# A change to a kernel

A Trainium2 kernel in raw Bass. Each change is traced through the code before it is run; then its result is given, and at the end why.

## The inputs

From the reference program:

~~~python
kernel_name = 'mk_seq_postln_d2_jaxref_r8_f1d74d'
~~~

The reference program's inputs, by name, type and shape:

~~~text
L0_attn_hidden_states: float32 [2, 2048, 128]
L0_attn_conv_w: float32 [128, 4]
L0_attn_Wq: float32 [128, 64]
L0_attn_Wk: float32 [128, 64]
L0_attn_Wv: float32 [128, 128]
L0_attn_Wb: float32 [128, 4]
L0_attn_Wg: float32 [128, 128]
L0_attn_norm_w: float32 [32]
L0_attn_Wo: float32 [128, 128]
L0_ffn_gate_w: float32 [128, 8]
L0_ffn_w1: float32 [8, 128, 512]
L0_ffn_b1: float32 [8, 512]
L0_ffn_w2: float32 [8, 512, 128]
L0_ffn_b2: float32 [8, 128]
L1_attn_wq_w: float32 [128, 128]
L1_attn_wq_b: float32 [128]
L1_attn_wk_w: float32 [128, 128]
L1_attn_wk_b: float32 [128]
L1_attn_wv_w: float32 [128, 128]
L1_attn_wv_b: float32 [128]
L1_attn_wo_w: float32 [128, 128]
L1_attn_wo_b: float32 [128]
L1_ffn_Wr: float32 [128, 8]
L1_ffn_br: float32 [8]
L1_ffn_W1: float32 [8, 128, 256]
L1_ffn_W3: float32 [8, 128, 256]
L1_ffn_W2: float32 [8, 256, 128]
~~~

## The kernel

This version passes the check below. Parts that the changes do not touch are left out, as marked.

~~~python
from contextlib import ExitStack
import concourse.bass as bass
from concourse import mybir
F32 = mybir.dt.float32
U32 = mybir.dt.uint32
I32 = mybir.dt.int32
ALU = mybir.AluOpType
ACT = mybir.ActivationFunctionType
AX = mybir.AxisListType
P = 128
B, L, D = 2, 2048, 128
BLOCKS = B * L // P
PER = BLOCKS // B
H, DK, DV = 4, 16, 32
# ... lines 15 to 17 left out
NC = P // CH
KC = 3
WID = 2 * QK + 2 * D + H
RW = DV + DK
E = 8
EPS = 1e-5
def spread(ap, n):
    return ap.unsqueeze(len(ap.shape)).broadcast_to([*ap.shape, n])
# ... lines 26 to 29 left out
def give_back(nc, but=()):
    with nc.Block() as block:
        @block.gpsimd
        def _(pool):
            nc.clear_and_free_semaphores([s for s in TAKEN if all(s is not b for b in but)])
    TAKEN[:] = but
# ... lines 36 to 41 left out
GROUPS = B * PER // 4
# ... lines 43 to 50 left out
    at = (g % B) * L + (g // B) * 512
# ... lines 52 to 64 left out
def stage_project(nc, io, sb):
    with ExitStack() as st:
        def tmp(name, shp):
            return st.enter_context(nc.sbuf_tensor(name, shp, F32))
        def sem(name):
            return take(nc, name)
        def bank(name, shp):
            return st.enter_context(nc.psum_tensor(name, shp, F32))
        x, vk, kq, kqT, gk, gateT, mb, ident = (sb[n] for n in ("r", "vk", "kq", "kqT", "gk", "gateT", "mb", "ident"))
# ... lines 74 to 87 left out
        x_in, w_in, cw_in = [sem(f"x_in{g}") for g in range(GROUPS)], sem("w_in"), sem("cw_in")
        const, masks = sem("p_const"), sem("p_masks")
# ... lines 90 to 99 left out
        with nc.Block() as block:
            @block.sync
            def _(sp):
                for g in range(2):
                    sp.dma_start(x[:, blocks_of(g)], x_dram[:, g % B, g // B]).then_inc(x_in[g], 16)
                sp.dma_start(cw[:, :], io["L0_conv_w"][:, :]).then_inc(cw_in, 16)
                for n, c in (("L0_Wk", 0), ("L0_Wq", QK), ("L0_Wb", QKW), ("L0_Wv", QKW + H), ("L0_Wg", QKW + H + D)):
                    sp.dma_start(wall[:, c:c + io[n].shape[1]], io[n][:, :]).then_inc(w_in, 16)
                for g in range(2, GROUPS):
                    sp.dma_start(x[:, blocks_of(g)], x_dram[:, g % B, g // B]).then_inc(x_in[g], 16)
                for g in range(GROUPS):
                    sp.wait_ge(a_done, g + 1)
                    sp.dma_start(a_dram[:, blocks_of(g)], a16[g % 2][:, :, :, :].rearrange("p n h c -> p n (h c)")).then_inc(stored[g % 2], 16)
                for i in range(2):
                    sp.wait_ge(stored[i], 16 * GROUPS // 2)
# ... lines 115 to 281 left out
            def _(dve):
                def convolve(g):
                    out, b, at = conv[g % 2][:, :], g % B, 512 * (g // B)
# ... lines 285 to 315 left out
                nc.vector.tensor_reduce(cau[:, :], cau4[:, :, :].rearrange("p c l -> p l c"), AX.X, ALU.add).then_inc(masks, 1)
                nc.vector.tensor_reduce(mask_s[:, :], sub8[:, :, :].rearrange("p c l -> p l c"), AX.X, ALU.add).then_inc(masks, 1)
                nc.vector.tensor_reduce(eye[:, :], ident[:, :].rearrange("p (c l) -> p l c", c=NC), AX.X, ALU.add).then_inc(masks, 1)
                dve.wait_ge(masks, 3)
                dve.wait_ge(cw_in, 16)
                convolve(0)
                for g in range(GROUPS + 2):
# ... lines 323 to 326 left out
                    if g < GROUPS:
                        normalise(g)
# ... lines 329 to 334 stand in the diff
        def tmp(name, shp):
# ... lines 336 to 341 stand in the diff
        a_turned = sem("a_turned")
        a_in, t_set, step, turned, stored, back = (sem(n) for n in ("a_in", "t_set", "i_step", "turned", "i_stored", "i_back"))
        a_view, t_view = (t[:, :, :, :, :].rearrange("p s h i j -> p (s h) i j") for t in (A2, T))
        by_head = [A[:, s].rearrange("p i h j -> p h i j") for s in range(SU)]
        with nc.Block() as block:
# ... lines 347 to 367 stand in the diff
            def _(dve):
                dve.wait_ge(a_in, 16)
# ... lines 370 to 372 left out
                for m in range(SUB - 1):
# ... lines 374 to 378 left out
                    nc.vector.tensor_tensor(pr, a_view[:, :, m + 1:, m:m + 1].broadcast_to(shape),
                                            t_view[:, :, m:m + 1, 0:cols].broadcast_to(shape), ALU.mult).then_inc(step, 1)
                    dve.wait_ge(step, 2 * m + 1)
# ... lines 382 to 387 stand in the diff
            return st.enter_context(nc.sbuf_tensor(name, shp, F32))
        def sem(name):
            return take(nc, name)
        def bank(name, shp):
            return st.enter_context(nc.psum_tensor(name, shp, F32))
# ... lines 393 to 399 left out
        S = tmp("S", [P, NC, B, DV])
        psY, psZ = bank("d_psY", [P, B * H, RW]), bank("d_psZ", [P, B * H, RW])
        psC, psS, psO = bank("d_psC", [P, NC, 512]), bank("d_psS", [P, B, DV]), bank("d_psO", [P, B, P])
        vk_in, kq_in, gk_in, y_ps, y_sb, z_ps, z_sb, w_ps, uw_done, c_ps, on_done, mt_done, qe_done, s_ps, s_sb, o_ps, o_done, const = (
# ... lines 404 to 415 left out
            def _(sp):
                for t in range(PER):
                    if t:
                        sp.wait_ge(y_ps, t)
                    sp.dma_start(vk_now[:, :, :].rearrange("p h c -> p (h c)"), vk[:, t].rearrange("p b h c -> p (b h c)")).then_inc(vk_in, 16)
                    if t:
                        sp.wait_ge(z_ps, t)
                    sp.dma_start(gk_now[:, :, :].rearrange("p h c -> p (h c)"), gk[:, t].rearrange("p b h c -> p (b h c)")).then_inc(gk_in, 16)
                    if t:
                        sp.wait_ge(c_ps, t)
                    sp.dma_start(kq_now[:, :, :].rearrange("p h c -> p (h c)"), kq[:, t].rearrange("p b h c -> p (b h c)")).then_inc(kq_in, 16)
                sp.wait_ge(kq_in, 16 * PER)
            @block.gpsimd
            def _(pool):
                pool.memset(S[:, 0], 0.0).then_inc(const, 1)
                pool.memset(mt[:, :, :, :], 0.0).then_inc(const, 1)
                pool.memset(uw[:, :], 0.0).then_inc(const, 1)
                for t in range(PER):
                    for i, used in ((0, y_ps), (1, w_ps)):
                        if t:
                            pool.wait_ge(used, t)
                        for b in range(B):
                            n = t + b * PER
                            ins = pool.tensor_tensor(tb[i][:, b], tinv[:, n].rearrange("p (h i) -> p h i", h=H).unsqueeze(2).broadcast_to([P, H, 2, SUB]),
                                                     spread(mb[:, n], SUB), ALU.mult)
                        ins.then_inc(expanded[i], 1)
# ... lines 442 to 524 left out
            def _(act):
                for t in range(PER):
                    act.wait_ge(y_ps, t + 1)
                    if t:
                        act.wait_ge(uw_done, t)
                    act.activation(wide(y0), psY[:, :, :], ACT.Copy).then_inc(y_sb, 1)
                    act.wait_ge(z_ps, t + 1)
                    act.activation(wide(zz), psZ[:, :, :], ACT.Copy, scale=mask_s[:, 1:2]).then_inc(z_sb, 1)
                    act.wait_ge(c_ps, t + 1)
                    if t >= 2:
                        act.wait_ge(s_sb, NC * (t - 1) + 1)
                        act.wait_ge(o_done, t)
                    act.activation(on[t % 2][:, :, :, :], psC[:, :, 0:B * P].rearrange("p c (b l) -> p c b l", b=B)[:, :, :, RW:RW + 2 * CH], ACT.Copy)\
                        .then_inc(on_done, 1)
# ... lines 539 to 581 left out
        def tmp(name, shp):
            return st.enter_context(nc.sbuf_tensor(name, shp, F32))
        def sem(name):
            return take(nc, name)
        def bank(name, shp):
            return st.enter_context(nc.psum_tensor(name, shp, F32))
        oT, gateT, r, ident, ones_h = (sb[n] for n in ("oT", "gateT", "r", "ident", "ones_h"))
        wo, wn, nw = tmp("c_wo", [H * DV, D]), tmp("c_wn", [H * DV, D]), tmp("c_nw", [P, 1])
# ... lines 590 to 593 left out
        psB, psO = [bank(f"c_psB{i}", [P, 512]) for i in range(2)], [bank(f"c_psO{i}", [P, 4, D]) for i in range(2)]
        o_in, router_set, squared, m_ps, m_sb, guess, root, spread_ps, gated, scaled, o_ps, r_done, wn_done = (sem(f"c_{n}") for n in (
            "o_in", "router_set", "squared", "m_ps", "m_sb", "guess", "root", "spread_ps", "gated", "scaled", "o_ps", "r_done", "wn_done"))
# ... lines 597 to 618 left out
            def _(act):
                def widen(g):
                    act.wait_ge(root, NEWTON * g + NEWTON)
                    if g >= 2:
                        act.wait_ge(spread_ps, g - 1)
                    act.activation(wide[g % 2][:, :, :, :], spread(rs[:, blocks_of(g), :], DV), ACT.Copy).then_inc(widened, 1)
                for g in range(GROUPS):
                    if g >= 2:
                        act.wait_ge(m_ps, g - 1)
                    act.activation(sq[g % 2][:, :], channels(o_flat, g), ACT.Square).then_inc(squared, 1)
                    if g:
                        widen(g - 1)
                widen(GROUPS - 1)
# ... lines 632 to 711 left out
def stage_norm(nc, io, sb, tag, router=None, router_in=None, routed=None, pending=()):
    ways, outs = routed if routed is not None else (0, None)
    with ExitStack() as st:
        def tmp(name, shp):
            return st.enter_context(nc.sbuf_tensor(f"{tag}_{name}", shp, F32))
        def sem(name):
            return take(nc, f"{tag}_{name}")
        def sems(name):
            return [sem(f"{name}{b}") for b in range(B)]
        r, x, xT, ident = sb["r"], sb["x"], sb.get("xT"), sb["ident"]
# ... lines 722 to 727 left out
        step_done, rooted, n_done, copied, t_ps, t_sb, t_out, l_ps, l_done, sent = (sems(n) for n in (
            "step", "rooted", "n_done", "copied", "t_ps", "t_sb", "t_out", "l_ps", "l_done", "sent"))
# ... lines 730 to 732 left out
        if router is not None:
            xs = [tmp(f"xs{b}", [P, 4, P]) for b in range(B)]
            psT = [st.enter_context(nc.psum_tensor(f"{tag}_psT{b}", [P, 512], F32)) for b in range(B)]
# ... lines 736 to 816 left out
                def _(pool):
                    for t in range(PER // 4):
                        for b in range(B):
                            if t:
                                pool.wait_ge(summed[b], ways * t)
                            for k in range(4):
                                for w in range(ways):
                                    n = 4 * t + b * PER + k
                                    at = sb["slot"][w][:, n:n + 1]
                                    pool.indirect_dma_start(out=y[b][:, 4 * w + k], out_offset=None, in_=outs,
                                                            in_offset=bass.IndirectOffsetOnAxis(ap=at, axis=0)).then_inc(got[b], 16)
            if router is None:
                @block.sync
                def _(sp):
                    out = io["out"].rearrange("b (t k p) d -> p b t k d", p=P, k=4)
                    with sp.Fori(0, PER // 4) as t:
                        for b in range(B):
                            sp.wait_ge(n_done[b], t + 1)
                            sp.dma_start(out[:, b, bass.ds(t, 1)].rearrange("p a k d -> p (a k) d"), xn[b][:, :, :])\
                                .then_inc(sent[b], 16)
                    for b in range(B):
                        sp.wait_ge(sent[b], 16 * (PER // 4))
            else:
                @block.sync
                def _(sp):
                    for signal, total in pending:
                        sp.wait_ge(signal, total)
# ... lines 844 to 881 left out
def stage_single(nc, io, sb, tag, w_in, wa, wb, b2):
    F = io["L0_ffn_w1"].shape[2]
    NF = F // P
    PACK = 8
    WORDS = -(-TILES // PACK)
# ... lines 887 to 889 left out
    with ExitStack() as st:
        def tmp(name, shp, dt=F32):
            return st.enter_context(nc.sbuf_tensor(f"{tag}_{name}", shp, dt))
        def sem(name):
            return take(nc, f"{tag}_{name}")
        def bank(name, shp):
            return st.enter_context(nc.psum_tensor(f"{tag}_{name}", shp, F32))
        lg, xe, ident, slot_of = sb["logits"], sb["xe"], sb["ident"], sb["slot"]
# ... lines 898 to 900 left out
        before, ones = tmp("before", [P, P], F16), tmp("ones", [P, P], F16)
        tri = tmp("tri", [BLOCKS, BLOCKS + 1])
# ... lines 903 to 922 left out
        psX, psR, psC = bank("psX", [P, 512]), bank("psR", [P, 512]), bank("psC", [P, 512])
        const, step, exped, weighed, selected, counted, upto_done, placed, hot, found, decoded, numbered, packed, read, stored = (sem(n) for n in (
            "const", "step", "exped", "weighed", "selected", "counted", "upto_done", "placed", "hot", "found", "decoded", "numbered", "packed",
            "read", "stored"))
# ... lines 927 to 934 left out
        def expert(eng, g):
            at = eng.value_load(words[0:1, g // PACK:g // PACK + 1], min_val=0, max_val=2 ** 24 - 1) if g % PACK == 0 else expert.word[eng]
# ... lines 937 to 941 left out
        with nc.Block() as block:
# ... lines 943 to 963 left out
            def _(pool):
# ... lines 965 to 967 left out
                pool.iota(code[:, :], pattern=[[P, BLOCKS]], base=-B * L // 2, channel_multiplier=1, allow_small_or_imprecise_dtypes=True)
                pool.iota(tile_no[:, :], pattern=[[0, 1]], base=0, channel_multiplier=1, allow_small_or_imprecise_dtypes=True)
# ... lines 970 to 972 left out
                pool.memset(tri[:, :], 1.0)
# ... lines 974 to 976 left out
                pool.affine_select(out=before[:, :], in_=before[:, :], compare_op=ALU.is_ge, fill=0.0, base=-1, pattern=[[1, P]],
                                   channel_multiplier=-1)
                pool.affine_select(out=tri[:, :], in_=tri[:, :], compare_op=ALU.is_ge, fill=0.0, base=-1, pattern=[[1, BLOCKS + 1]],
                                   channel_multiplier=-1).then_inc(const, 1)
                for j in range(PACK):
# ... lines 982 to 987 stand in the diff
                    if g < TILES:
                        if g >= ROWS:
# ... lines 990 to 992 left out
                    if g >= BACK:
                        n = g - BACK
                        pool.wait_ge(rooted, next(m for m, b in enumerate(batches) if n in b) + 1)
# ... lines 996 to 999 left out
            def _(pe):
                pe.wait_ge(b1_in, 16)
                nc.tensor.transpose(psY[0][:, 0:E * NF], b1_rows[:, :], ident[0:E * NF, 0:E * NF]).then_inc(b1_ps, 1)
# ... lines 1003 to 1078 left out
            def _(dve):
# ... lines 1080 to 1139 left out
                dve.wait_ge(w_in, 16 * 3)
                dve.wait_ge(read, 1)
                for g in range(TILES):
                    add(g)
# ... lines 1144 to 1151 stand in the diff
    with ExitStack() as st:
        def tmp(name, shp):
            return st.enter_context(nc.sbuf_tensor(f"l_{name}", shp, F32))
        def sem(name):
            return take(nc, f"l_{name}")
# ... lines 1157 to 1181 stand in the diff
        a_ps, a_sb, d_ps, d_sb, s_sb, q_half, o_ps, o_sb, y_ps, z_done, stat, var, rooted, inv, shifted, xn_done, t_ps, t_sb, l_ps, l_sb = (sem(n) for n in (
            "a_ps", "a_sb", "d_ps", "d_sb", "s_sb", "q_half", "o_ps", "o_sb", "y_ps", "z_done", "stat", "var", "rooted", "inv", "shifted", "xn_done",
            "t_ps", "t_sb", "l_ps", "l_sb"))
        def flat(ap):
            return ap.rearrange("p a d -> p (a d)")
        def xe_of(g):
            return xe[:, blocks_of(g), 0:D]
        def state_of(g, c):
            at = g // B % 2
            if c == 0:
                return S[:, g % B, 1 - at, 3, 1]
            return S[:, g % B, at, (c - 1) // 2, (c - 1) % 2]
        def half(ch):
            return slice(ch * C, (ch + 1) * C)
# ... lines 1196 to 1209 stand in the diff
                    for n in range(blocks_of(g).start, blocks_of(g).stop):
                        pool.indirect_dma_start(out=xe[:, n, 0:D], out_offset=None, in_=io["outs0"],
                                                in_offset=bass.IndirectOffsetOnAxis(ap=slot[:, n:n + 1], axis=0)).then_inc(row_in[g], 16)
                def mask_q(g):
                    pool.wait_ge(q_sb, g + 1)
                    if g >= 2:
                        pool.wait_ge(a_ps, UNITS * (g - 1))
                    for j in range(NJ // 2):
                        pool.tensor_scalar(qm[g % 2][:, :, j], qT[g % 3][:, :, :], of_j[:, j:j + 1], None, ALU.mult).then_inc(qm_done, 1)
                def add_bias(g):
                    pool.wait_ge(row_in[g], 64)
# ... lines 1221 to 1244 stand in the diff
                    pe.wait_ge(row_in[g], 64)
                    if g:
                        pe.wait_ge(v_sb, g)
                    for k in range(4):
                        mm = nc.tensor.transpose(psR[0][:, k], xe[:, blocks_of(g).start + k, 0:D], ident[:, :])
                    mm.then_inc(x_ps, 1)
                def queries(g):
                    pe.wait_ge(x_sb, g + 1)
                    nc.tensor.matmul(flat(psR[0][:, :, :]), wT[:, 0], flat(xT[:, :, :]), start=True, stop=True).then_inc(q_ps, 1)
                def keys(g):
                    pe.wait_ge(q_half, g + 1)
                    nc.tensor.matmul(flat(psR[0][:, :, :]), wT[:, 1], flat(xT[:, :, :]), start=True, stop=True).then_inc(k_ps, 1)
# ... lines 1257 to 1270 left out
                def scores(g, pair):
                    n = 2 * g + pair
                    if pair == 0:
                        pe.wait_ge(qm_done, NJ // 2 * (g + 1))
                        pe.wait_ge(q_half, g + 1)
                        pe.wait_ge(k_sb, g + 1)
                    if n:
                        pe.wait_ge(a_sb, R * n)
                    for k in range(2):
                        for r in range(R):
                            for ch in range(2):
                                c = 4 * pair + 2 * k + ch
                                mm = nc.tensor.matmul(psA[r][half(ch), k], kT[g % 2][quad(r), 2 * pair + k, half(ch)],
                                                      qm[g % 2][quad(r), c].rearrange("p j l -> p (j l)"), start=True, stop=True)
                            if k:
                                mm.then_inc(a_ps, 1)
# ... lines 1287 to 1319 stand in the diff
                    if g:
                        pe.wait_ge(l_sb, g)
                    for k in range(4):
                        mm = nc.tensor.matmul(psR[1][:, k], oT[:, k].rearrange("p c l -> p (c l)"), wT[:, 3], start=True, stop=True)
# ... lines 1324 to 1345 stand in the diff
                values(0)
                for g in range(G + 2):
                    now, ahead, back, far = g < G, g + 1 < G, 1 <= g <= G, g >= 2
                    if now:
# ... lines 1350 to 1373 stand in the diff
            @block.scalar
            def _(act):
                def copy_x(g):
                    act.wait_ge(x_ps, g + 1)
                    act.activation(flat(xT[:, :, :]), flat(psR[0][:, :, :]), ACT.Copy).then_inc(x_sb, 1)
                def copy_q(g):
                    act.wait_ge(q_ps, g + 1)
                    if g >= 3:
                        act.wait_ge(qm_done, NJ // 2 * (g - 2))
                        act.wait_ge(o_ps, 2 * (g - 2))
                    act.activation(qT[g % 3][:, :, :].rearrange("p c l -> p (c l)"), flat(psR[0][:, :, :]), ACT.Identity, bias=b_q[:, 0:1]).then_inc(q_sb, 1)
                    if g >= 2:
                        act.wait_ge(a_ps, UNITS * (g - 1))
# ... lines 1387 to 1393 left out
                def copy_kt(g):
                    act.wait_ge(kt_ps, g + 1)
                    act.activation(flat(kt[g % 2][:, :, :]), flat(psR[1][:, :, :]), ACT.Copy).then_inc(kt_sb, 1)
                def copy_out(g):
                    act.wait_ge(o_ps, 2 * g + 2)
                    act.activation(oT[:, :, :, :].rearrange("p k c l -> p c k l"), psO[:, :, 0:4 * C].rearrange("p c (k l) -> p c k l", k=4),
                                   ACT.Copy).then_inc(o_sb, 1)
# ... lines 1401 to 1406 left out
                    for k in range(4):
                        act.activation(xe[:, blocks_of(g).start + k, 0:D], z[:, k], ACT.Identity, scale=rstd[:, k:k + 1], bias=shift[:, k:k + 1]).then_inc(xn_done, 1)
# ... lines 1409 to 1420 stand in the diff
                    if g + 1 < G:
                        copy_x(g + 1)
                    if g >= 2:
                        normalise(g - 2)
                    if 1 <= g <= G:
                        copy_out(g - 1)
                    if g + 1 < G:
# ... lines 1428 to 1430 left out
                    if g + 1 < G:
                        copy_k(g + 1)
                        copy_kt(g + 1)
                    if 1 <= g <= G:
                        root(g - 1)
            @block.vector
            def _(dve):
                v = nc.vector
                def mask_scores(g, pair):
                    n = R * (2 * g + pair)
                    if g:
                        dve.wait_ge(o_ps, 2 * g + pair - 1)
                    for r in range(R):
                        dve.wait_ge(a_ps, n + r + 1)
                        v.tensor_tensor(A[pair][:, r].rearrange("p k j l -> p (k j) l"), psA[r][:, :, :].rearrange("p k (j l) -> p (k j) l", l=C),
# ... lines 1446 to 1452 stand in the diff
                    for k in range(4):
                        if k:
                            dve.wait_ge(s_sb, 4 * g + k)
                        else:
                            dve.wait_ge(d_sb, g + 1)
                        v.tensor_tensor(S[:, g % B, g // B % 2, k], dS[:, k], state_of(g, 2 * k).unsqueeze(1).broadcast_to([P, 2, NJ * DH]),
                                        ALU.add).then_inc(s_sb, 1)
                def copy_v(g):
                    dve.wait_ge(v_ps, g + 1)
                    v.tensor_tensor(vw[g % 2][:, :, 1:NH + 1, 0:DH], psR[0][:, :, :].rearrange("p k (h d) -> p k h d", d=DH),
                                    b_v[:, :].rearrange("p (h d) -> p h d", d=DH).unsqueeze(1).broadcast_to([P, 4, NH, DH]), ALU.add).then_inc(v_sb, 1)
# ... lines 1464 to 1479 left out
                def invert_root(g):
                    dve.wait_ge(rooted, g + 1)
                    v.reciprocal(rstd[:, :], sd[:, :]).then_inc(inv, 1)
                    dve.wait_ge(inv, g + 1)
                    v.scalar_tensor_tensor(shift[:, :], mv[:, :, 0], -1.0, rstd[:, :], ALU.mult, ALU.mult).then_inc(shifted, 1)
# ... lines 1485 to 1508 stand in the diff
                        copy_logits(g - 2)
                    if 1 <= g <= G:
                        residual(g - 1)
                    if g + 1 < G:
                        copy_v(g + 1)
def stage_pairs(nc, io, sb, tag, v_in, wac, wb):
    F = io["L1_ffn_W1"].shape[2]
    NF = F // P
    WORDS = -(-2 * GR // 4)
# ... lines 1518 to 1520 left out
    with ExitStack() as st:
        def tmp(name, shp, dt=F32):
            return st.enter_context(nc.sbuf_tensor(f"{tag}_{name}", shp, dt))
        def sem(name):
            return take(nc, f"{tag}_{name}")
        def bank(name, shp):
            return st.enter_context(nc.psum_tensor(f"{tag}_{name}", shp, F32))
        lg, xe, ident = sb["logits"], sb["xe"], sb["ident"]
# ... lines 1529 to 1534 left out
        lo, hi, pair = tmp("lo", [P, BLOCKS]), tmp("hi", [P, BLOCKS]), tmp("pair", [P, BLOCKS])
        pair_no = tmp("pair_no", [P, PAIRS])
        sel = tmp("sel", [P, BLOCKS, PAIRS], F16)
        before, ones = tmp("before", [P, P], F16), tmp("ones", [P, P], F16)
        tri = tmp("tri", [BLOCKS, BLOCKS + 1])
# ... lines 1540 to 1560 left out
        psX, psT, psY, psR = bank("psX", [P, 512]), bank("psT", [P, 2 * NF, P]), bank("psY", [P, 2, D]), bank("psR", [P, 512])
        const, b_in, step, exped, recip, w_step, weighed, selected, counted, upto_done, placed = (sem(n) for n in (
            "const", "b_in", "step", "exped", "recip", "w_step", "weighed", "selected", "counted", "upto_done", "placed"))
# ... lines 1564 to 1566 left out
        x_ps, x_sb, h_ps, silu, h_done, t_ps, t_sb, y_ps, z_step, z_done, root, shifted, n_done, sent = (sem(n) for n in (
# ... lines 1568 to 1573 left out
        def experts(eng, g):
            at = eng.value_load(words[0:1, g // 2:g // 2 + 1], min_val=0, max_val=2 ** 24 - 1) if g % 2 == 0 else experts.word[eng]
# ... lines 1576 to 1638 left out
                def gather(g):
                    if g >= ROWS:
                        pool.wait_ge(z_done, g - ROWS + 1)
                    pool.indirect_dma_start(out=row[g % ROWS][:, :], out_offset=None, in_=x_dram,
                                            in_offset=bass.IndirectOffsetOnAxis(ap=read_at[:, g:g + 1], axis=0)).then_inc(row_in[g % ROWS], 16)
# ... lines 1644 to 1890 left out
def build(nc, io):
    TAKEN.clear()
    io["a_dram"] = nc.dram_tensor("a_dram", [B * L, H * SUB], F32, kind="Internal").ap()
    io["t_dram"] = nc.dram_tensor("t_dram", [B * L, H * SUB], F32, kind="Internal").ap()
    with ExitStack() as ctx:
        def keep(name, shp):
            return ctx.enter_context(nc.sbuf_tensor(name, shp, F32))
        sb = {"ident": keep("ident", [P, P]), "r": keep("r", [P, BLOCKS, D])}
# ... lines 1899 to 1904 stand in the diff
                return steps.enter_context(nc.sbuf_tensor(name, shp, F32))
            sb["vk"], sb["kq"], sb["gk"] = step("vk", [P, PER, B, H, RW]), step("kq", [P, PER, B, H, RW]), step("gk", [P, PER, B, H, CH])
# ... lines 1907 to 1913 left out
        w = {"wa": keep("wa", [D, E, F0]), "wb": keep("wb", [P, E * (F0 // P), D]), "b2": keep("b2", [P, E, D])}
        v = {"wac": keep("wac", [D, E, 2 * F1]), "wb": keep("vb", [P, E * (F1 // P), D])}
        router = [keep(f"router{i}", [D, P]) for i in range(2)]
        w_in, v_in, router_in = (take(nc, n) for n in ("m_w_in", "m_v_in", "router_in"))
        stage_close_delta(nc, io, sb, w, v, router, w_in, v_in, router_in)
        give_back(nc, (w_in, v_in, router_in))
        sb["xe"], sb["logits"] = keep("xe", [P, BLOCKS, XW]), keep("logits", [P, BLOCKS, E])
# ... lines 1921 to 1929 stand in the diff
    import numpy as _np
    import concourse.bacc as _bacc
    from concourse.bass_utils import run_bass_kernel_spmd as _run
    nc = _bacc.Bacc("TRN2", target_bir_lowering=False, num_devices=1)
    arrays, io = {}, {}
    for name in _INS:
# ... lines 1936 to 1938 left out
        io[short] = nc.dram_tensor(f"in_{name}", a.shape, mybir.dt.from_np(a.dtype), kind="ExternalInput").ap()
    io["out"] = nc.dram_tensor("out_0", (B, L, D), F32, kind="ExternalOutput").ap()
# ... lines 1941 to 1943 left out
~~~

## The check

Each version is built for the chip and then run in the instruction-level simulator with its race detector on. The run must end, and the outputs must be finite and agree with the reference within bounds. A version can fail by a data race, a semaphore race, a deadlock, NaN or inf, wrong values, a read of memory that it has not written, or a refusal by the build. The simulator fills memory that was never written with NaN and refuses most reads of bytes that still belong to an earlier tile.

## Change 1, to the kernel above

~~~diff
--- before.py
+++ after.py
@@ -329,6 +329,8 @@
                     if g >= 2:
                         mask_scores(g - 2, 0)
                         mask_scores(g - 2, 1)
+NH, LC = 16, 64
+DH = D // NH
 def stage_invert(nc, io, sb):
     SU = CH // SUB
     with ExitStack() as st:
@@ -336,6 +338,11 @@
             return st.enter_context(nc.sbuf_tensor(name, shp, F32))
         def sem(name):
             return take(nc, name)
+        w_raw, of_head, tri2 = tmp("l_w_raw", [D, 4, D]), tmp("l_of_head", [P, NH]), tmp("l_tri2", [P, 2, LC])
+        l_in, l_const, l_masks, l_ps = sem("l_in"), sem("l_const"), sem("l_masks"), sem("l_ps")
+        psW = st.enter_context(nc.psum_tensor("l_psW", [P, 4, P], F32))
+        wT, b_q, b_k, b_v, b_o, tri, of_j, of_jd, b_qj, S = (sb["l_" + n] for n in (
+            "wT", "b_q", "b_k", "b_v", "b_o", "tri", "of_j", "of_jd", "b_qj", "S"))
         A, T, TT = tmp("i_A", [P, SU, SUB, H, SUB]), tmp("i_T", [P, SU, H, SUB, SUB]), tmp("i_TT", [P, SU, SUB, H, SUB])
         A2 = tmp("i_A2", [P, SU, H, SUB, SUB])
         prod = tmp("i_prod", [P, SU * H * 64])
@@ -347,21 +354,44 @@
             @block.sync
             def _(sp):
                 sp.dma_start(A[:, :, :, :, :].rearrange("p s i h j -> p (s i h j)"), io["a_dram"].rearrange("(p i) c -> p (i c)", i=CH)).then_inc(a_in, 16)
+                for i, n in enumerate(("wq", "wk", "wv", "wo")):
+                    sp.dma_start(w_raw[:, i], io[f"L1_{n}_w"][:, :]).then_inc(l_in, 16)
+                sp.dma_start(b_q[:, :], io["L1_wq_b"].rearrange("(n a) -> n a", a=1)).then_inc(l_in, 16)
+                sp.dma_start(b_k[:, :], io["L1_wk_b"].rearrange("(n a) -> n a", a=1)).then_inc(l_in, 16)
+                sp.dma_start(b_v[:, :], io["L1_wv_b"].rearrange("(a e) -> a e", a=1).broadcast_to([P, D])).then_inc(l_in, 16)
+                sp.dma_start(b_o[:, :], io["L1_wo_b"].rearrange("(a e) -> a e", a=1).broadcast_to([P, D])).then_inc(l_in, 16)
                 t_out = io["t_dram"].rearrange("(p s j) c -> p s (j c)", s=SU, j=SUB)
                 sp.wait_ge(turned, SU)
                 sp.dma_start(t_out, TT[:, :, :, :, :].rearrange("p s j h i -> p s (j h i)")).then_inc(stored, 16)
                 sp.wait_ge(stored, 16)
                 sp.dma_start(sb["tinv"][:, :, :], io["t_dram"].rearrange("(n p) c -> p n c", p=P)).then_inc(back, 16)
                 sp.wait_ge(back, 16)
+                sp.wait_ge(l_in, 16 * 8)
             @block.gpsimd
             def _(pool):
                 pool.memset(T[:, :, :, :, :], 0.0).then_inc(t_set, 1)
                 pool.wait_ge(t_set, 1)
                 pool.memset(T[:, :, :, :, :].rearrange("p s h i j -> p (s h) (i j)")[:, :, 0:SUB * SUB:SUB + 1], 1.0).then_inc(t_set, 1)
+                pool.memset(tri2[:, :, :], 1.0).then_inc(l_const, 1)
+                pool.memset(of_head[:, :], 1.0).then_inc(l_const, 1)
+                for ap, base, pattern, mult, at in ((tri2[:, :, :], 0, [[-LC, 2], [0, LC]], 1, 2), (of_head[:, :], 0, [[-DH, NH]], 1, 2),
+                                                    (tri2[:, :, :], 0, [[LC, 2], [1, LC]], -1, 3), (of_head[:, :], DH - 1, [[DH, NH]], -1, 4)):
+                    pool.wait_ge(l_const, at)
+                    pool.affine_select(out=ap, in_=ap, compare_op=ALU.is_ge, fill=0.0, base=base, pattern=pattern,
+                                       channel_multiplier=mult).then_inc(l_const, 1)
+                pool.memset(S[:, :, 1, 3, 1], 0.0)
+            @block.tensor
+            def _(pe):
+                pe.wait_ge(l_in, 16 * 8)
+                for i in range(4):
+                    mm = nc.tensor.transpose(psW[:, i], w_raw[:, i], sb["ident"][:, :])
+                mm.then_inc(l_ps, 1)
             @block.scalar
             def _(act):
                 act.wait_ge(a_in, 16)
                 act.activation(A2[:, 0], by_head[0], ACT.Copy).then_inc(a_turned, 1)
+                act.wait_ge(l_ps, 1)
+                act.activation(wT[:, :, :].rearrange("p a d -> p (a d)"), psW[:, :, :].rearrange("p a d -> p (a d)"), ACT.Copy)
                 act.wait_ge(step, 2 * (SUB - 1))
                 act.activation(TT[:, 0], T[:, 0].rearrange("p h i j -> p j h i"), ACT.Copy).then_inc(turned, 1)
             @block.vector
@@ -382,6 +412,13 @@
                     nc.vector.tensor_tensor(t_view[:, :, m + 1:, 0:cols], t_view[:, :, m + 1:, 0:cols], pr, ALU.subtract).then_inc(step, 1)
                 dve.wait_ge(step, 2 * (SUB - 1))
                 nc.vector.tensor_copy(TT[:, 1], T[:, 1].rearrange("p h i j -> p j h i")).then_inc(turned, 1)
+                dve.wait_ge(l_const, 6)
+                nc.vector.tensor_reduce(tri[:, :], tri2[:, :, :].rearrange("p c l -> p l c"), AX.X, ALU.add)
+                nc.vector.tensor_reduce(of_j[:, :], of_head[:, :].rearrange("p (r j) -> p j r", j=4), AX.X, ALU.add).then_inc(l_masks, 1)
+                dve.wait_ge(l_masks, 1)
+                dve.wait_ge(l_in, 16 * 8)
+                nc.vector.tensor_copy(of_jd[:, :].rearrange("p (j d) -> p j d", d=DH), spread(of_j[:, :], DH))
+                nc.vector.tensor_scalar(b_qj[:, :], of_j[:, :], b_q[:, 0:1], None, ALU.mult)
 def stage_delta(nc, io, sb):
     with ExitStack() as st:
         def tmp(name, shp):
@@ -982,6 +1019,8 @@
                     pool.wait_ge(const, 2 + j)
                     pool.affine_select(out=pack[:, :], in_=pack[:, :], compare_op=ALU.not_equal, fill=float(E ** j), base=-j,
                                        pattern=[[-PACK, WORDS]], channel_multiplier=1).then_inc(const, 1)
+                for vw in sb["l_vw"]:
+                    pool.memset(vw[:, :, :, :], 0.0)
                 pool.wait_ge(decoded, 1)
                 pool.wait_ge(stored, 16)
                 for g in range(TILES + BACK):
@@ -1144,8 +1183,7 @@
                     if g + 1 in cuts:
                         roots(cuts.index(g + 1) - 1)
 def stage_attend(nc, io, sb, router):
-    NH, C = 16, 64
-    DH, R = D // NH, 4
+    C, R = LC, 4
     NJ = NH // R
     UNITS = 2 * R
     G = GROUPS
@@ -1157,25 +1195,21 @@
         def bank(name, shp):
             return st.enter_context(nc.psum_tensor(f"l_{name}", shp, F32))
         xe, ident, slot, logits = sb["xe"], sb["ident"], sb["slot"], sb["logits"]
-        w_raw, wT = tmp("w_raw", [D, 4, D]), tmp("wT", [D, 4, D])
-        b_q, b_k, b_v, b_o = tmp("b_q", [D, 1]), tmp("b_k", [D, 1]), tmp("b_v", [P, D]), tmp("b_o", [P, D])
-        tri2, tri, of_head, of_j, b_qj, of_jd = tmp("tri2", [P, 2, C]), tmp("tri", [P, C]), tmp("of_head", [P, NH]), tmp("of_j", [P, NJ]), tmp("b_qj", [P, NJ]), tmp("of_jd", [P, NJ * DH])
+        wT, b_q, b_k, b_v, b_o, tri, of_j, of_jd, b_qj, vw, S = (sb["l_" + n] for n in (
+            "wT", "b_q", "b_k", "b_v", "b_o", "tri", "of_j", "of_jd", "b_qj", "vw", "S"))
         xT, xs, z, oT = tmp("xT", [D, 4, P]), tmp("xs", [D, 4, P]), tmp("z", [P, 4, D]), tmp("oT", [D, 4, 2, C])
         qT = [tmp(f"qT{i}", [D, 8, C]) for i in range(3)]
         rooms = [sb["spare"][:, i * 4 * 512:(i + 1) * 4 * 512] for i in range(4)]
         qm = [t.rearrange("p (c j l) -> p c j l", c=8, j=NJ) for t in rooms[0:2]]
         kT = [tmp(f"kT{i}", [D, 4, P]) for i in range(2)]
         kt = [tmp(f"kt{i}", [P, 4, D]) for i in range(2)]
-        vw = [tmp(f"vw{i}", [P, 4, NH + 1, 4 * DH]) for i in range(2)]
         A = [t.rearrange("p (r k j l) -> p r k j l", r=R, k=2, j=NJ) for t in rooms[2:4]]
-        S, dS = tmp("S", [P, B, 2, 4, 2, NJ * DH]), tmp("dS", [P, 4, 2, NJ * DH])
+        dS = tmp("dS", [P, 4, 2, NJ * DH])
         stats, mv, ve, sd, rstd, shift = (tmp(n, shp) for n, shp in (("stats", [P, 4, 6]), ("mv", [P, 4, 2]), ("ve", [P, 4]), ("sd", [P, 4]),
                                                                      ("rstd", [P, 4]), ("shift", [P, 4])))
         psA = [bank(f"psA{r}", [P, 2, NJ * C]) for r in range(R)]
         psO = bank("psO", [P, 2, 512])
         psR = [bank(f"psR{i}", [P, 4, P]) for i in range(2)]
-        const, masks, w_in, bq_in, bk_in, bv_in, bo_in, w_ps, w_sb = (sem(n) for n in (
-            "const", "masks", "w_in", "bq_in", "bk_in", "bv_in", "bo_in", "w_ps", "w_sb"))
         row_in = [sem(f"row_in{g}") for g in range(G)]
         x_ps, x_sb, xb_done, q_ps, q_sb, qm_done, k_ps, k_sb, kt_ps, kt_sb, v_ps, v_sb = (sem(n) for n in (
             "x_ps", "x_sb", "xb_done", "q_ps", "q_sb", "qm_done", "k_ps", "k_sb", "kt_ps", "kt_sb", "v_ps", "v_sb"))
@@ -1196,14 +1230,6 @@
         def quad(r):
             return slice(32 * r, 32 * r + 32)
         with nc.Block() as block:
-            @block.sync
-            def _(sp):
-                for i, n in enumerate(("wq", "wk", "wv", "wo")):
-                    sp.dma_start(w_raw[:, i], io[f"L1_{n}_w"][:, :]).then_inc(w_in, 16)
-                sp.dma_start(b_q[:, :], io["L1_wq_b"].rearrange("(n a) -> n a", a=1)).then_inc(bq_in, 16)
-                sp.dma_start(b_k[:, :], io["L1_wk_b"].rearrange("(n a) -> n a", a=1)).then_inc(bk_in, 16)
-                sp.dma_start(b_v[:, :], io["L1_wv_b"].rearrange("(a e) -> a e", a=1).broadcast_to([P, D])).then_inc(bv_in, 16)
-                sp.dma_start(b_o[:, :], io["L1_wo_b"].rearrange("(a e) -> a e", a=1).broadcast_to([P, D])).then_inc(bo_in, 16)
             @block.gpsimd
             def _(pool):
                 def gather(g):
@@ -1221,24 +1247,14 @@
                     pool.wait_ge(x_ps, g + 1)
                     pool.tensor_tensor(xe_of(g), xe_of(g), b_o[:, :].unsqueeze(1).broadcast_to([P, 4, D]), ALU.add).then_inc(xb_done, 1)
                 gather(0)
-                pool.memset(tri2[:, :, :], 1.0).then_inc(const, 1)
-                pool.memset(of_head[:, :], 1.0).then_inc(const, 1)
-                for ap, base, pattern, mult, at in ((tri2[:, :, :], 0, [[-C, 2], [0, C]], 1, 2), (of_head[:, :], 0, [[-DH, NH]], 1, 2),
-                                                    (tri2[:, :, :], 0, [[C, 2], [1, C]], -1, 3), (of_head[:, :], DH - 1, [[DH, NH]], -1, 4)):
-                    pool.wait_ge(const, at)
-                    pool.affine_select(out=ap, in_=ap, compare_op=ALU.is_ge, fill=0.0, base=base, pattern=pattern,
-                                       channel_multiplier=mult).then_inc(const, 1)
-                for i in range(2):
-                    pool.memset(vw[i][:, :, :, :], 0.0).then_inc(const, 1)
-                pool.memset(S[:, :, 1, 3, 1], 0.0).then_inc(const, 1)
                 gather(1)
-                pool.wait_ge(masks, 2)
-                pool.wait_ge(bo_in, 16)
-                for g in range(G):
-                    if g + 2 < G:
-                        gather(g + 2)
+                mask_q(0)
+                add_bias(0)
+                for g in range(1, G):
+                    if g + 1 < G:
+                        gather(g + 1)
+                    mask_q(g)
                     add_bias(g)
-                    mask_q(g)
             @block.tensor
             def _(pe):
                 def turn_x(g):
@@ -1287,33 +1303,34 @@
                 def deltas(g):
                     pe.wait_ge(kt_sb, g + 1)
                     pe.wait_ge(v_sb, g + 1)
+                    if g >= 2:
+                        pe.wait_ge(t_sb, g - 1)
                     for k in range(4):
                         for n, rows in enumerate((half(0), slice(0, P))):
                             for r in range(R):
                                 mm = nc.tensor.matmul(psR[1][quad(r), k, 32 * n:32 * n + 32], kt[g % 2][rows, k, quad(r)],
                                                       vw[g % 2][rows, k, 1 + NJ * r:1 + NJ * r + NJ, 0:DH], start=True, stop=True)
                     mm.then_inc(d_ps, 1)
-                def attend(g, pair):
-                    if pair == 0:
-                        if g:
-                            pe.wait_ge(o_sb, g)
-                    pe.wait_ge(s_sb, 4 * g + 2 * pair + 2)
-                    for k in range(2):
-                        for ch in range(2):
-                            c = 4 * pair + 2 * k + ch
-                            for r in range(R):
-                                nc.tensor.matmul(psO[quad(r), ch, half(2 * pair + k)], state_of(g, c)[quad(r)], qT[g % 3][quad(r), c],
-                                                 start=(pair == 0 and k == 0), stop=False, skip_group_check=True)
-                    pe.wait_ge(a_sb, UNITS * g + R * pair + R)
-                    for k in range(2):
-                        for j in range(NJ):
-                            for r in range(R):
-                                for ch in range(2):
-                                    at = 4 * DH * (1 + NJ * r + j) - DH * j
-                                    mm = nc.tensor.matmul(psO[quad(r), ch, half(2 * pair + k)],
-                                                          vw[g % 2][half(ch), 2 * pair + k].rearrange("p h c -> p (h c)")[:, at:at + 4 * DH],
-                                                          A[pair][half(ch), r, k, j], start=False, stop=(j == NJ - 1), skip_group_check=True)
-                    mm.then_inc(o_ps, 1)
+                def attend(g, k):
+                    pair = k // 2
+                    if k == 0 and g:
+                        pe.wait_ge(o_sb, g)
+                    pe.wait_ge(s_sb, 4 * g + k + 1)
+                    for ch in range(2):
+                        for r in range(R):
+                            nc.tensor.matmul(psO[quad(r), ch, half(k)], state_of(g, 2 * k + ch)[quad(r)], qT[g % 3][quad(r), 2 * k + ch],
+                                             start=(k == 0), stop=False, skip_group_check=True)
+                    if k % 2 == 0:
+                        pe.wait_ge(a_sb, UNITS * g + R * pair + R)
+                    for j in range(NJ):
+                        for r in range(R):
+                            for ch in range(2):
+                                at = 4 * DH * (1 + NJ * r + j) - DH * j
+                                mm = nc.tensor.matmul(psO[quad(r), ch, half(k)],
+                                                      vw[g % 2][half(ch), k].rearrange("p h c -> p (h c)")[:, at:at + 4 * DH],
+                                                      A[pair][half(ch), r, k % 2, j], start=False, stop=(j == NJ - 1), skip_group_check=True)
+                    if k % 2:
+                        mm.then_inc(o_ps, 1)
                 def output(g):
                     pe.wait_ge(o_sb, g + 1)
                     pe.wait_ge(d_sb, min(g + 2, G))
@@ -1324,22 +1341,18 @@
                     mm.then_inc(y_ps, 1)
                 def turn_normed(g):
                     pe.wait_ge(xn_done, 4 * g + 4)
-                    pe.wait_ge(d_sb, min(g + 3, G))
                     pe.wait_ge(z_done, g + 1)
+                    pe.wait_ge(kt_sb, min(g + 3, G))
                     for k in range(4):
                         mm = nc.tensor.transpose(psR[1][:, k], xe[:, blocks_of(g).start + k, 0:D], ident[:, :])
                     mm.then_inc(t_ps, 1)
                 def route(g):
                     pe.wait_ge(t_sb, g + 1)
+                    pe.wait_ge(d_sb, min(g + 3, G))
                     for k in range(4):
                         mm = nc.tensor.matmul(psR[1][:, k, 0:E], xs[:, k], router[:, 0:E], start=True, stop=True)
                     mm.then_inc(l_ps, 1)
-                pe.wait_ge(w_in, 64)
-                for i in range(4):
-                    mm = nc.tensor.transpose(psR[1][:, i], w_raw[:, i], ident[:, :])
-                mm.then_inc(w_ps, 1)
                 turn_x(0)
-                pe.wait_ge(w_sb, 1)
                 queries(0)
                 keys(0)
                 turn_keys(0)
@@ -1350,24 +1363,27 @@
                         scores(g, 0)
                     if ahead:
                         turn_x(g + 1)
-                    if now:
-                        deltas(g)
                     if back:
-                        attend(g - 1, 1)
+                        attend(g - 1, 2)
                     if ahead:
                         queries(g + 1)
+                    if back:
+                        attend(g - 1, 3)
                     if far:
                         turn_normed(g - 2)
                     if now:
+                        deltas(g)
                         scores(g, 1)
+                    if ahead:
+                        keys(g + 1)
+                    if now:
+                        attend(g, 0)
                     if far:
                         route(g - 2)
-                    if ahead:
-                        keys(g + 1)
                     if back:
                         output(g - 1)
                     if now:
-                        attend(g, 0)
+                        attend(g, 1)
                     if ahead:
                         values(g + 1)
                         turn_keys(g + 1)
@@ -1409,12 +1425,8 @@
                 def copy_normed(g):
                     act.wait_ge(t_ps, g + 1)
                     act.activation(flat(xs[:, :, :]), flat(psR[1][:, :, :]), ACT.Copy).then_inc(t_sb, 1)
-                act.wait_ge(w_ps, 1)
-                act.activation(flat(wT[:, :, :]), flat(psR[1][:, :, :]), ACT.Copy).then_inc(w_sb, 1)
                 copy_x(0)
-                act.wait_ge(masks, 4)
                 copy_q(0)
-                act.wait_ge(bk_in, 16)
                 copy_k(0)
                 copy_kt(0)
                 for g in range(G + 2):
@@ -1446,7 +1458,8 @@
                                         tri[:, :].unsqueeze(1).broadcast_to([P, 2 * NJ, C]), ALU.mult).then_inc(a_sb, 1)
                 def keep_deltas(g):
                     dve.wait_ge(d_ps, g + 1)
-                    dve.wait_ge(masks, 4) if g == 0 else dve.wait_ge(s_sb, 4 * g)
+                    if g:
+                        dve.wait_ge(s_sb, 4 * g)
                     v.tensor_tensor(dS[:, :, :, :], psR[1][:, :, 0:2 * NJ * DH].rearrange("p k (n e) -> p k n e", n=2),
                                     of_jd[:, :].unsqueeze(1).unsqueeze(1).broadcast_to([P, 4, 2, NJ * DH]), ALU.mult).then_inc(d_sb, 1)
                 def add_states(g):
@@ -1485,24 +1498,14 @@
                 def copy_logits(g):
                     dve.wait_ge(l_ps, g + 1)
                     v.tensor_copy(logits[:, blocks_of(g)], psR[1][:, :, 0:E]).then_inc(l_sb, 1)
-                dve.wait_ge(const, 6)
-                v.tensor_reduce(tri[:, :], tri2[:, :, :].rearrange("p c l -> p l c"), AX.X, ALU.add).then_inc(masks, 1)
-                dve.wait_ge(bq_in, 16)
-                v.tensor_reduce(of_j[:, :], of_head[:, :].rearrange("p (r j) -> p j r", j=NJ), AX.X, ALU.add).then_inc(masks, 1)
-                dve.wait_ge(masks, 2)
-                v.tensor_copy(of_jd[:, :].rearrange("p (j d) -> p j d", d=DH), spread(of_j[:, :], DH)).then_inc(masks, 1)
-                v.tensor_scalar(b_qj[:, :], of_j[:, :], b_q[:, 0:1], None, ALU.mult).then_inc(masks, 1)
-                dve.wait_ge(const, 9)
-                dve.wait_ge(bv_in, 16)
                 copy_v(0)
                 for g in range(G + 2):
                     now, far = g < G, g >= 2
+                    if far:
+                        invert_root(g - 2)
                     if now:
                         mask_scores(g, 0)
                         keep_deltas(g)
-                    if far:
-                        invert_root(g - 2)
-                    if now:
                         add_states(g)
                         mask_scores(g, 1)
                     if far:
@@ -1899,6 +1902,9 @@
         io["outs0"] = nc.dram_tensor("outs0_dram", [TILES * P, D], F32, kind="Internal").ap()
         io["xe_dram"] = nc.dram_tensor("xe_dram", [B * L, XW], F32, kind="Internal").ap()
         sb["spare"], sb["ones_h"] = keep("spare", [P, 2 * B * L]), keep("ones_h", [P, H])
+        for n, shp in (("wT", [D, 4, D]), ("b_q", [D, 1]), ("b_k", [D, 1]), ("b_v", [P, D]), ("b_o", [P, D]), ("tri", [P, LC]), ("of_j", [P, 4]),
+                       ("of_jd", [P, 4 * DH]), ("b_qj", [P, 4]), ("S", [P, B, 2, 4, 2, 4 * DH])):
+            sb["l_" + n] = keep("l_" + n, shp)
         sb["oT"], sb["gateT"] = sb["spare"][:, 0:B * L].rearrange("p (b l) -> p b l", b=B), sb["spare"][:, B * L:2 * B * L]
         with ExitStack() as steps:
             def step(name, shp):
@@ -1921,9 +1927,11 @@
         sb["x"] = sb["xe"][:, :, 0:D]
         sb["slot"] = ctx.enter_context(nc.sbuf_tensor("slot", [P, BLOCKS], U32))
         stage_norm(nc, io, sb, "n0", router[0], router_in=router_in)
-        stage_single(nc, io, sb, "e0", w_in, **w)
-        give_back(nc, (v_in,))
-        stage_attend(nc, io, sb, router[1])
+        with ExitStack() as att:
+            sb["l_vw"] = [att.enter_context(nc.sbuf_tensor(f"l_vw{i}", [P, 4, NH + 1, 4 * DH], F32)) for i in range(2)]
+            stage_single(nc, io, sb, "e0", w_in, **w)
+            give_back(nc, (v_in,))
+            stage_attend(nc, io, sb, router[1])
         give_back(nc, (v_in,))
         stage_pairs(nc, io, sb, "e1", v_in, **v)
 def kernel(**inputs):
~~~

### Trace

1. Hunks in order.
 - Globals `NH, LC = 16, 64`, `DH = 8`.
 - `stage_invert`: temporaries `w_raw`, `of_head`, `tri2`, bank `psW`, semaphores `l_in`, `l_const`, `l_masks`, `l_ps`, eight loads, Pool masks, four PE transposes, an ACT copy to `wT`, five DVE operations.
 - `stage_single`: Pool zeroes both `l_vw`.
 - `stage_attend`: tensors come from `sb`; the sync block, constants and their waits go. Pool order is `mask_q` before `add_bias`, gather one trip ahead. `attend` is split by k (0..3), `deltas` moves after `turn_normed`, waits on `psR[1]` change, and DVE runs `invert_root` first.
 - `build`: keeps for `l_*`, and an `att` stack for `l_vw`.

2. Who writes the moved names before `stage_attend` reads them? `wT`: ACT copy from `psW`. `b_q`, `b_k`, `b_v`, `b_o`: DMAs. `tri`, `of_j`, `of_jd`, `b_qj`: DVE. `S[:, :, 1, 3, 1]`: Pool memset. `vw`: memsets in `stage_single`. All eleven names are covered, and `build` creates the ten `l_` names before the steps stack and `l_vw` before `stage_single`.

3. `l_in` is shared by eight DMAs. Could a partial count fool a wait? PE, DVE and SP all wait for `16 * 8` = 128, the full total, so no intermediate count is used. SP issues the eight loads before `sp.wait_ge(turned, SU)`, so nothing on SP blocks them.

4. `l_const`: two memsets give 2; selects wait 2, 2, 3, 4 and bring it to 6. Select three rewrites `tri2` after select one (count 3); select four rewrites `of_head` after select two (count 4). DVE waits 6. `of_jd` and `b_qj` read `of_j` after `l_masks` 1, and `b_q` after `l_in` 128. This closes.

5. `psW` is [128, 4, 128] fp32, 2048 bytes, one bank; the four transposes do not accumulate and only the last increments `l_ps`. MATMULs complete in program order by the Trainium skill, so the ACT copy is covered. ACT waits `l_ps` between its A2 copy and the TT copy; PE depends only on DMAs, so no cycle arises. `ident` is read by `stage_project` earlier.

6. The `wT` copy, `tri`, `of_jd`, `b_qj`, the `S` memset and the `vw` memsets have no increment. Their readers sit in later `nc.Block()` bodies, with `give_back` between. What a block's exit drains is not in the printed lines; every stage hands its results over at such an end, so this remains a residual risk rather than a shown fault.

7. Space. Added throughout: `wT` 2048, `b_v` 512, `b_o` 512, `tri` 256, `of_jd` 128, `S` 4096, plus small ones, about 7.6 KB. `l_vw` is 2 × 8704 bytes, now live in `stage_single` too, and released before `stage_pairs`. The total cannot be formed because F0, F1 and many temporaries are left out.

8. `psR[1]` users in PE trip g: `turn_normed(g-2)`, `deltas(g)`, `route(g-2)`, `output(g-1)`, `turn_keys(g+1)`. Each writer needs its predecessor's reader.
 - `turn_normed(g-2)` follows `turn_keys(g)`; `kt_sb >= min(g+1, G)` is copy_kt(g).
 - `deltas(g)` follows `turn_normed(g-2)`; `t_sb >= g-1` is copy_normed(g-2).
 - `route(g-2)` waits `d_sb >= min(g+1, G)`, that is keep_deltas(g).
 - `output(g-1)` waits `l_sb >= g-1`, copy_logits(g-2).
 - `turn_keys(g+1)` still follows `output(g-1)`; its waits are left out and its predecessor is unchanged, `deltas(0)` at trip 0 included.

9. Ends of that chain. Trip 0: `deltas(0)` waits `kt_sb` 1. Trip 1: `deltas(1)` follows `turn_keys(1)`, `kt_sb` 2; `output(0)` waits `d_sb` 2. Trip G (8): `turn_normed(6)` follows `output(6)`, and `z_done >= 7` covers residual(6). Trip 9: `turn_normed(7)` waits `z_done` 8, after `output(7)`. No reader is left unguarded.

10. Does putting `turn_normed` ahead of `deltas` make a cycle? At g = 3, PE waits `xn_done` 8 from ACT normalise(1), which needs DVE `invert_root(1)`. With the old DVE order, `keep_deltas(3)` would have preceded it and locked. The new order runs `invert_root(1)` first; it needs `rooted` 2 from ACT root(1) at the end of ACT trip 2, reached after `turn_keys(3)` of PE trip 2. ACT's copy_out(2) needs `o_ps` 6, from `attend(2, 3)`, issued before `turn_normed(1)`. The remaining lines before copy_normed are partly left out; copy_q(4)'s `q_ps` comes from `queries(4)`, also issued earlier. No cycle is seen.

11. `attend` split. k = 0 waits `s_sb >= 4g+1`, and reads `state_of(g, 0)` (the state from g-2) and `state_of(g, 1)` = slot `(0, 0)`, written by the first `add_states`. k = 3 reads c = 6, slot `(2, 1)`, and c = 7, slot `(3, 0)`, under `4g+4`. `a_sb` at k = 0 is 8g+4, at k = 2 is 8g+8; k = 1 and 3 inherit them on the queue.

12. PSUM bits: `start=(k == 0)` fires once for each bank `ch` and quadrant `r`, before any other matmul of that group in it. Later k find clear bits on their own columns and overwrite, then add over j. By the Trainium skill that is the first of the two safe idioms for groups sharing a zero region. `o_sb >= g` at k = 0 protects copy_out(g-1).

13. Operands overwritten. `A[0]` for g waits `o_ps >= 2g-1`, reached by `attend(g-1, 1)`; `A[1]` waits 2g, by `attend(g-1, 3)`. `vw[(g+1)%2]` is rewritten by `copy_v(g+1)` after `values(g+1)`, issued behind `attend(g-1, 3)`. `qT` slot reuse waits `o_ps >= 2(g-2)` and `qm_done`. `oT` is rewritten at `o_ps` 2g, after `output(g-2)` in trip g-1. `S[..., 3]` of g-4's slot is rewritten only after `mask_scores(g, 0)` saw `attend(g-1, 1)`, hence after `attend(g-2, 0)`.

14. DVE against PE: `scores(g, 1)` needs `a_sb` 4(2g+1), done by `mask_scores(g, 0)` before `keep_deltas(g)`; `deltas(g)` precedes it on PE. `attend(g, 0)` needs `add_states(g)`, which precedes `mask_scores(g, 1)`. `copy_logits(g-2)` and `residual(g-1)` match `route` and `output`. DVE's order agrees with PE's.

15. Pool: gathers 0, 1, then 2 at g = 1, up to 7 at g = 6; all eight are issued. `gather(g+1)` precedes `mask_q(g)`, so `turn_x(g+1)`, which follows `scores(g, 0)`, is fed. `mask_q(g)` needs `q_sb` from trip g-1. `add_bias(g-1)` follows only `mask_q(g-1)`, so `residual(g-1)` can proceed. Removed waits `bo_in`, `bk_in`, `masks`, `w_sb` are replaced by `l_in`, `l_masks` and the stage boundary.

16. Weighing: no printed fault. The riskiest new access is `deltas(g)` writing `psR[1]` after `turn_normed(g-2)`, closed by `pe.wait_ge(t_sb, g - 1)`; the reverse direction is closed by `route`'s `d_sb` wait. Space and block-end ordering remain unprovable. The forecast is that it will pass.

Verdict before the run: it passes the check (chance of passing: 82 in 100).

### Result

The version passed the check. It also gave the right result on a Trainium2 chip.

## Why change 1 passed

A near version deadlocked:

~~~text
DeadlockException: Deadlock detected!
simulate(): machine quiescent with 5 timeline(s) still parked — deadlock:
  Core 0: PE waits for ACT, ACT waits for DVE, DVE waits for PE.
  The program has branches, so an instruction said to be still to come may never run.
  Core 0: PE is stuck at I-10340 (EventSemaphore, just before kernel.py:1347): l_xn_done (Sem133) is 0 and must be >= 4. ACT I-12043 (Activation, kernel.py:1424) would add 1, but comes 1 instruction after I-12042, where ACT is stuck; 31 more instructions would add to it.
[cut]
~~~

From that version to this one:

~~~diff
--- before.py
+++ after.py
@@ -1502,10 +1502,9 @@
                 for g in range(G + 2):
                     now, far = g < G, g >= 2
+                    if far:
+                        invert_root(g - 2)
                     if now:
                         mask_scores(g, 0)
                         keep_deltas(g)
-                    if far:
-                        invert_root(g - 2)
-                    if now:
                         add_states(g)
                         mask_scores(g, 1)
~~~

The easiest place to break was PE's new order. Trip g now runs `turn_normed(g - 2)` before `deltas(g)`; previously `deltas` came first. `turn_normed(0)`, in trip 2, waits `pe.wait_ge(xn_done, 4 * g + 4)`, which is 4. Those increments come from ACT's normalising activations, which read the `rstd` and `shift` that DVE makes in `invert_root(0)`. So `invert_root(g - 2)` must run on DVE before anything that waits for `deltas(g)`.

The new lines `if far: invert_root(g - 2)`, ahead of `mask_scores(g, 0)` and `keep_deltas(g)`, ensure this. `invert_root(0)` needs only `rooted` 1, from `root(0)` at the end of ACT trip 1.

The near version kept `invert_root` after `keep_deltas`. In trip 2, `keep_deltas(2)` waits `d_ps` 3 from `deltas(2)`, queued on PE behind `turn_normed(0)`. The message names this ring: PE waits for ACT at `l_xn_done` 0, needing 4; ACT waits for DVE; DVE waits for PE. ACT's I-12042 is likely the wait on DVE's `shifted`, and DVE's stop likely `keep_deltas(2)`; neither is named by wait.

The deciding rule comes from the code: each engine takes its instructions in order, so no wait may need work queued behind it. In the kernel before the change, `deltas(g)` preceded `turn_normed(g - 2)`, which made the old DVE order safe.

The trace in hindsight. The forecast was right. Step 10 decided it: it found that the old DVE order would have locked with the new PE order, and that running `invert_root` first opens the ring. It worked trip 3, `xn_done` 8; the near run stopped one trip sooner, in trip 2 at 4.

One count is false: step 1 lists five DVE operations in `stage_invert`, but the diff adds four (two `tensor_reduce`, a `tensor_copy` and a `tensor_scalar`). Nothing in the trace rests on that count.

Step 16 named `deltas(g)` writing `psR[1]` as the riskiest access, a sound check but not the place the near run broke. Step 6 (block exit) rested on what a block's exit drains, which the document does not show; step 7 (the space total), part of step 8 (the waits of `turn_keys`) and part of step 10 (ACT's lines before `copy_normed`) rested on left-out lines. The build and the clean run settle space and those orders in the simulator; the chip run showed the right result.

To carry over. When one engine's queue is reordered so that a wait moves ahead of a producer, follow that wait through the other engines and check that none of them must first consume that producer; here `invert_root` had to move ahead of `keep_deltas`.
